# A change to a kernel

A Trainium2 kernel in raw Bass. Each change is traced through the code before it is run; then its result is given, and at the end why.

## The inputs

From the reference program:

~~~python
kernel_name = 'mk_vit_tower_cls_d1_tok_img256_r4_dd69ae'
~~~

The reference program's inputs, by name, type and shape:

~~~text
x: float32 [16, 3, 64, 64]
cls_tok: float32 [1, 1, 64]
L0_tok_ln1_g: float32 [192]
L0_tok_ln1_b: float32 [192]
L0_tok_W1: float32 [192, 64]
L0_tok_b1: float32 [64]
L0_tok_ln2_g: float32 [64]
L0_tok_ln2_b: float32 [64]
L0_tok_Wp1: float32 [64, 64]
L0_tok_bp1: float32 [64]
L0_tok_lnp_g: float32 [64]
L0_tok_lnp_b: float32 [64]
L0_tok_Wp2: float32 [64, 64]
L0_tok_bp2: float32 [64]
L0_attn_Wq: float32 [64, 64]
L0_attn_Wk: float32 [64, 64]
L0_attn_Wv: float32 [64, 64]
L0_attn_bias_table: float32 [1023, 8]
L0_attn_ln_gamma: float32 [64]
L0_attn_ln_beta: float32 [64]
L0_ffn_attention_mask: float32 [8, 1, 1, 1024]
L0_ffn_wr: float32 [64, 1]
L0_ffn_br: float32 [1]
L0_ffn_w1: float32 [64, 256]
L0_ffn_b1: float32 [256]
L0_ffn_w2: float32 [256, 64]
L0_ffn_b2: float32 [64]
~~~

## The kernel

This version passes the check below. Parts that the changes do not touch are left out, as marked.

~~~python
from contextlib import ExitStack
import numpy as np
import concourse.bass as bass
from concourse import mybir
F32 = mybir.dt.float32
I32 = mybir.dt.int32
ALU = mybir.AluOpType
ACT = mybir.ActivationFunctionType
AX = mybir.AxisListType.X
B, J, E, H, D = 16, 64, 64, 8, 8
NP = B // 2
S = 3 * J + 1
PF = 192
PK = PF // 2
NT = 8
HID = 256
U = S + 2 * J
KEEP = int(0.5 * S) - 1
ROUNDS = (KEEP + 7) // 8
G = 4
GC = 2 * S
BT = (5, 3, 4, 2)
CB = (6, 7, 5, 3)
RB = (0, 1, 4, 2)
UB = (0, 1, 4)
MB = (2, 0, 1, 4)
KB, QB = (4, 6), (7, 5)
HB = (0, 5)
PVB = (0, 1, 2, 0)
TABLE = [(0, 0), (0, 1), (1, 0), (1, 1)]
TABLE_AT = (0, 2, 3, 4)
LN_EXP = "natural_log_exp_and_others"
EPS = 1e-5
CONST = [("ident", 128), ("cent", 128), ("same_head", 128), ("headmask", 8), ("half", 2), ("twice_ident", 64),
         ("same_image", 128)]
TOKW = [("wp1", 64), ("wp2", 64), ("g2", 1), ("b2", 1), ("g3", 1), ("b3", 1), ("bp2", 1),
        ("a_gamma", 1), ("a_beta", 1), ("ffn_b2", 1), ("wp2_bd", 128)]
ATTW = [("wq_bd", 128), ("wk_bd", 128), ("wv_bd", 128), ("wv", 64), ("wv_pair", 128)]
FFNW = [("ffn_w1", 256), ("ffn_w2", 128), ("ffn_b1", 2), ("wr_rows", NP * B)]
def columns(fields):
    at, out = 0, {}
    for name, n in fields:
        out[name] = (at, at + n)
        at += n
    return out, at
def bc(ap, axis, n):
    shape = list(ap.shape)
    return ap.unsqueeze(axis).broadcast_to(shape[:axis] + [n] + shape[axis:])
def build(nc, patches_tm, patches_fm, w1_pack, const, rows, tokw, attw, ffnw, toeplitz, table_cls,
          pick, br, out):
    with ExitStack() as ctx:
        def sb(name, *shape):
            return ctx.enter_context(nc.sbuf_tensor(name, list(shape), F32))
        def sem(name):
            return ctx.enter_context(nc.semaphore(name))
        bank = [ctx.enter_context(nc.psum_tensor(f"bank{i}", [128, 512], F32)) for i in range(8)]
# ... lines 57 to 60 left out
        row = sb("row", 128, 5 * E)
        tkw = sb("tkw", 128, columns(TOKW)[1])
        atw = sb("atw", 128, columns(ATTW)[1])
        ffw = sb("ffw", 128, columns(FFNW)[1])
        toep = sb("toep", 128, 4, U)
        tcls = sb("tcls", 128, 2, H)
        sel16 = sb("sel16", B, NP, 128)
        br16 = sb("br16", B, 1)
        def view(tile, fields, name):
            a, b = columns(fields)[0][name]
            return tile[:, a:b]
        ident, cent = view(cst, CONST, "ident"), view(cst, CONST, "cent")
        half, same_image = view(cst, CONST, "half"), view(cst, CONST, "same_image")
        w1 = w1p[:, 0:2 * E].rearrange("p (c f) -> p c f", c=2)
# ... lines 75 to 121 left out
        k_h = sb("k_h", 128, H, NP * J)
# ... lines 123 to 157 left out
        zq = sb("zq", 128, G, GC)
        rstd = sb("rstd", 128, G, GC)
        zr = sb("zr", 128, G, 2, S)
        h2 = sb("h2", 128, G, 2, S)
        x2 = sb("x2", 128, G, GC)
        xh = sb("xh", 128, G, GC)
        gl = k_h[:, :, :].rearrange("p h n -> p (h n)")[:, 0:4 * GC].rearrange("p (a n) -> p a n", a=4)
        w16 = sb("w16", B, S)
        cur = sb("cur", B, 2, S)
        top8 = sb("top8", B, ROUNDS, 8)
        gt = sb("gt", B, S)
        ngt = sb("ngt", B, 1)
        eq = sb("eq", B, S)
        cum = sb("cum", B, S)
        zero16 = sb("zero16", B, S)
        left = sb("left", B, 1)
        tie = sb("tie", B, S)
        chosen = sb("chosen", B, S)
        mw = sb("mw", B, S)
        yb = zz[:, :, :, :].rearrange("p g a q -> p g (a q)")
        yw = zr[:, :, :, :].rearrange("p g a q -> p g (a q)")
        res = zq
        names = """
            in_tm0 in_tm1 in_tokw in_attw in_toep in_ffnw in_pick res01_ready res23_ready out_done
            set_pool fold1_ready rT_ready xclsT_ready xT_ready xT1_ready xTm_ready kT_ready
            kh1_ready cfac_ready cls_qkv cterm_ready tb0_ready tb_ready x2_ready xh_ready yw_ready
            in_w1 in_fm0 in_rows in_fm1 in_const ln_done st_v_ready rs1 crc_ready csq_ready y_ready
            sq_y yT_psum yT_ready ss_y rs2 css_ready rs_c z_ready sq_z ss_z rs3 zn_psum h1_ready
            ss_h rs4 x_psum k_psum q_psum q_ready kh0_ready scls_psum scls_ready ein_ready eT_psum
            e_ready tb_psum pv_psum eT_ready ecin_ready ec_ready pvT_psum pvT_ready v_psum vx_ready
            hf_psum hbias_ready hb_ready vt_psum vT_ready cq_in_ready cq_e_ready zc_psum hc_psum
            zq_ready hq_ready zvar_psum hvar_psum zrs_ready hrs_ready f2_psum yb_ready f1_psum
            gl_ready gw_ready colmean_ready gwc_ready gwf_ready st_ready st_d_ready c_raw_ready
            cr_ready y_proj ys_ready wg_ready wp2s_ready wg_bd_ready wp2c_ready z_psum zs_ready
            xcls_ready zn_ready xclsT_psum hbc_ready cls_psum qm_ready h_psum hs_ready crs_ready cr2_ready sq_h xn_ready
            q2_ready cq_psum cq_cc_ready cq_mx cq_s_ready cq_v_ready cq_den_ready cq_n_ready
            cq_r_ready cq_o_ready s_psum mx0_ready mx_ready den_ready rden_ready o_ready rsum_psum
            vx2_ready bT_psum zz_ready zr_ready h2_ready w16_psum w16_ready top_ready rep_ready
            gt_ready eq_ready cum_ready chosen_ready mw_ready mwb_psum
        """.split()
        s = {n: sem(n) for n in names}
        block = ctx.enter_context(nc.Block())
        @block.sync
        def _(sp):
            sp.dma_start(w1p[:, :], w1_pack).then_inc(s["in_w1"], 16)
            sp.dma_start(ptm[:, 0:4, :], patches_tm[:, 0:4, :]).then_inc(s["in_tm0"], 16)
            sp.dma_start(ptm[:, 4:8, :], patches_tm[:, 4:8, :]).then_inc(s["in_tm1"], 16)
            sp.dma_start(tkw[:, :], tokw).then_inc(s["in_tokw"], 16)
            sp.dma_start(atw[:, :], attw).then_inc(s["in_attw"], 16)
            sp.dma_start(toep[:, :, :], toeplitz).then_inc(s["in_toep"], 16)
            sp.dma_start(tcls[:, :, :], table_cls).then_inc(s["in_toep"], 16)
            sp.dma_start(ffw[:, :], ffnw).then_inc(s["in_ffnw"], 16)
            sp.dma_start(sel16[:, :, :], pick).then_inc(s["in_pick"], 16)
            sp.dma_start(br16[:, :], br.unsqueeze(0).broadcast_to([B, 1])).then_inc(s["in_pick"], 16)
            for i, g in enumerate((0, 2, 1, 3)):
                sp.wait_ge(s["res01_ready" if g < 2 else "res23_ready"], i // 2 + 1)
                sp.dma_start(out[:, g, :], res[:, g, :]).then_inc(s["out_done"], 16)
            sp.wait_ge(s["out_done"], 16 * G)
        @block.gpsimd
        def _(pool):
            pool.memset(eps[:, :], EPS).then_inc(s["set_pool"], 1)
            pool.memset(inv_pf[:, :], 1.0 / PF).then_inc(s["set_pool"], 1)
            pool.memset(ones_row[:, :], 1.0).then_inc(s["set_pool"], 1)
            pool.memset(wg_bd[:, :], 0.0).then_inc(s["set_pool"], 1)
            pool.memset(wp2c_bd[:, :], 0.0).then_inc(s["set_pool"], 1)
            pool.memset(zero16[:, :], 0.0).then_inc(s["set_pool"], 1)
            pool.memset(q_bd[:, :, :], 0.0).then_inc(s["set_pool"], 1)
            pool.memset(vx[:, :, :, :, :], 0.0).then_inc(s["set_pool"], 1)
            pool.memset(o[:, :, :, :, :, :].rearrange("p a t b h d -> p (a t b h d)"), 0.0)\
                .then_inc(s["set_pool"], 1)
            pool.wait_ge(s["set_pool"], 9)
            for h in range(2):
                pool.memset(vx[64 * h:64 * h + 64, :, :, h::2, 8:9].rearrange("p a b c d -> p (a b) (c d)"),
                            1.0).then_inc(s["set_pool"], 1)
            pool.wait_ge(s["set_pool"], 11)
            pool.wait_ge(s["in_toep"], 32)
            pool.tensor_tensor(fold1[:, :, :], toep[:, :, 0:S], toep[:, :, J:J + S], ALU.add)\
                .then_inc(s["fold1_ready"], 1)
            pool.wait_ge(s["fold1_ready"], 1)
            pool.tensor_tensor(fold[:, :, :], fold1[:, :, :], toep[:, :, 2 * J:2 * J + S], ALU.add)\
                .then_inc(s["fold1_ready"], 1)
            pool.wait_ge(s["fold1_ready"], 2)
            pool.tensor_copy(rT[:, :, 0:S - 1], fold[:, :, 1:S]).then_inc(s["rT_ready"], 1)
            pool.tensor_copy(rT[:, :, S - 1:S], fold[:, :, 0:1]).then_inc(s["rT_ready"], 1)
            pool.wait_ge(s["xclsT_ready"], 1)
            for a in range(2):
                pool.wait_ge(s["xT_ready" if a == 0 else "xT1_ready"], 1)
                pool.tensor_scalar(xTm[:, 4 * a:4 * a + 4, :], xT[:, 4 * a:4 * a + 4, :], xclsT[:, 0:1], None,
                                   ALU.subtract).then_inc(s["xTm_ready"], 1)
            pool.wait_ge(s["kT_ready"], 2)
            for h in range(4):
                pool.tensor_scalar(k_h[:, h, 256:512], kT[:, 256:512], view(cst, CONST, "headmask")[:, h:h + 1],
                                   None, ALU.mult).then_inc(s["kh1_ready"], 1)
            pool.wait_ge(s["cfac_ready"], 2)
            pool.wait_ge(s["cls_qkv"], 3)
            for t, n in ((0, 128), (1, J + 1)):
                pool.tensor_tensor(cterm[0:n, t, :, :], vcls[0:n, :].rearrange("p (h d) -> p h d", h=H),
                                   bc(cfac[0:n, t, :], 2, D), ALU.mult).then_inc(s["cterm_ready"], 1)
            pool.wait_ge(s["cterm_ready"], 2)
            for t in range(2):
                rows_t = 128 if t == 0 else J + 1
                for g in range(2):
                    pool.wait_ge(s["tb0_ready"], 2 * t + g + 1)
                    pool.tensor_tensor(
                        tb[0:rows_t, t, 8 * g:8 * g + 8, :], tb[0:rows_t, t, 8 * g:8 * g + 8, :],
                        bc(cterm[0:rows_t, t].rearrange("p h d -> p (h d)"), 1, 8), ALU.add)\
                        .then_inc(s["tb_ready"], 1)
            pool.wait_ge(s["cq_e_ready"], 2)
            pool.wait_ge(s["vT_ready"], 1)
            pool.tensor_tensor(cq_v[:, :, :], cq_e[:, :, :], vT[:, :, :], ALU.mult).then_inc(s["cq_v_ready"], 1)
            for g in range(G):
                pool.wait_ge(s["x2_ready"], g + 1)
                pool.tensor_tensor(xh[:, g, :], x2[:, g, :], h2[:, g].rearrange("p a q -> p (a q)"),
                                   ALU.add).then_inc(s["xh_ready"], 1)
            pool.wait_ge(s["xh_ready"], 2)
            for g in range(2):
                pool.wait_ge(s["yw_ready"], g + 1)
                pool.tensor_tensor(res[:, g, :], yw[:, g, :], xh[:, g, :], ALU.add).then_inc(s["res01_ready"], 1)
        @block.scalar
        def _(act):
            act.dma_start(pfm[:, :, 0:512], patches_fm[:, :, 0:512]).then_inc(s["in_fm0"], 16)
            act.dma_start(row[:, :], rows.unsqueeze(0).broadcast_to([128, 5 * E])).then_inc(s["in_rows"], 16)
            act.dma_start(pfm[:, :, 512:1024], patches_fm[:, :, 512:1024]).then_inc(s["in_fm1"], 16)
            act.dma_start(cst[:, :], const).then_inc(s["in_const"], 16)
            act.preload_act_table_set(LN_EXP)
            lns = [0]
            def inverse_std(dst, mid, src, scale, done):
                act.activation(mid, src, ACT.Ln, bias=eps[:, :], scale=scale).then_inc(s["ln_done"], 1)
                lns[0] += 1
                act.wait_ge(s["ln_done"], lns[0])
                return act.activation(dst, mid, ACT.Exp, scale=-0.5).then_inc(s[done], 1)
            act.wait_ge(s["set_pool"], 1)
            act.wait_ge(s["st_v_ready"], 1)
            inverse_std(rs[:, 0, :], lnv[:, 0, :], st_v[:, :], 1.0 / PF, "rs1")
# ... lines 292 to 327 left out
            def keys_queries(a):
                act.wait_ge(s["k_psum"], a + 1)
                act.activation(kT[:, 256 * a:256 * a + 256], bank[KB[a]][:, 0:256], ACT.Copy)\
                    .then_inc(s["kT_ready"], 1)
                act.wait_ge(s["q_psum"], a + 1)
                act.activation(q_bd[0:64, 4 * a:4 * a + 4, 0:64],
                               bank[QB[a]][0:64, 0:256].rearrange("p (a j) -> p a j", a=4),
                               ACT.Copy, scale=E ** -0.5).then_inc(s["q_ready"], 1)
            def head_keys(a, heads):
                act.wait_ge(s["kT_ready"], a + 1)
                for h in heads:
                    act.activation(k_h[:, h, 256 * a:256 * a + 256], kT[:, 256 * a:256 * a + 256], ACT.Copy,
                                   scale=view(cst, CONST, "headmask")[:, h:h + 1])\
                        .then_inc(s["kh0_ready" if a == 0 else "kh1_ready"], 1)
            def class_scores_out(a):
                act.wait_ge(s["scls_psum"], a + 1)
                act.activation(s_cls[:, 4 * a:4 * a + 4, :],
                               bank[2][:, 32 * a:32 * a + 32].rearrange("p (a h) -> p a h", a=4), ACT.Copy)\
                    .then_inc(s["scls_ready"], 1)
            def exps(p):
                act.wait_ge(s["ein_ready"], p + 1)
                if p >= 2:
                    act.wait_ge(s["eT_psum"], p - 1)
                act.activation(e[:, p % 2, :], e_in[:, p % 2].rearrange("p h k -> p (h k)"), ACT.Exp)\
                    .then_inc(s["e_ready"], 1)
            def table_out(t, g):
                n = 2 * t + g
                rows_t = 128 if t == 0 else J + 1
                act.wait_ge(s["tb_psum"], n + 1)
                act.activation(tb[0:rows_t, t, 8 * g:8 * g + 8, :],
                               bank[5][0:rows_t, :].rearrange("p (a f) -> p a f", a=8), ACT.Copy)\
                    .then_inc(s["tb0_ready"], 1)
            def weights_out(p):
                act.wait_ge(s["eT_psum"], p + 1)
                if p >= 2:
                    act.wait_ge(s["pv_psum"], p - 1)
                act.activation(eT[:, p % 2].rearrange("p a n -> p (a n)"), bank[6 + p % 2][:, :], ACT.Copy)\
                    .then_inc(s["eT_ready"], 1)
            def class_key_exp(g):
                act.wait_ge(s["ecin_ready"], g + 1)
                act.activation(ec[:, 2 * g:2 * g + 2, :], ec_in[:, 2 * g:2 * g + 2, :], ACT.Exp)\
                    .then_inc(s["ec_ready"], 1)
            def softmax_part_out(g):
                act.wait_ge(s["pvT_psum"], g + 1)
                act.activation(pvT[:, 2 * g:2 * g + 2, :],
                               bank[1][:, 128 * g:128 * g + 128].rearrange("p (a j) -> p a j", a=2), ACT.Copy)\
                    .then_inc(s["pvT_ready"], 1)
# ... lines 375 to 379 left out
            act.wait_ge(s["v_psum"], 1)
            act.wait_ge(s["set_pool"], 8)
            act.activation(vx[0:64, :, :, 0::2, 0:D].rearrange("p a b t d -> p (a b) t d"),
                           bank[0][0:64, :].rearrange("p (a t d) -> p a t d", t=2, d=D), ACT.Copy)\
# ... lines 384 to 390 left out
            act.activation(hb[:, :, 0:J], bank[1][:, :].rearrange("p (a j) -> p a j", a=NP), ACT.Identity,
                           bias=hbias[:, :]).then_inc(s["hb_ready"], 1)
            table_out(*TABLE[0])
            for p in range(2, NP):
# ... lines 395 to 413 left out
            def squares(name, g):
                act.wait_ge(s["zc_psum" if name == "z" else "hc_psum"], g + 1)
                act.activation(zq[:, g, :], bank[CB[g]][:, 0:GC], ACT.Square)\
                    .then_inc(s["zq_ready" if name == "z" else "hq_ready"], 1)
            def inverse_stds(name, g):
                act.wait_ge(s["zvar_psum" if name == "z" else "hvar_psum"], g + 1)
                inverse_std(rstd[:, g, :], rstd[:, g, :], bank[RB[g]][:, 0:GC], 1.0 / E,
                            "zrs_ready" if name == "z" else "hrs_ready")
# ... lines 422 to 435 left out
            squares("h", 3)
            inverse_stds("h", 2)
            inverse_stds("h", 3)
            act.preload_act_table(ACT.Gelu_apprx_tanh)
            b1 = view(ffw, FFNW, "ffn_b1")
            def ffn_out(g):
                act.wait_ge(s["f2_psum"], 4 * g + 4)
                act.activation(yb[:, g, :], bank[CB[g]][:, 0:GC], ACT.Identity, bias=view(tkw, TOKW, "ffn_b2"))\
                    .then_inc(s["yb_ready"], 1)
            for n in range(4 * G):
                act.wait_ge(s["f1_psum"], n + 1)
                if n >= 4:
                    act.wait_ge(s["f2_psum"], n - 3)
                act.activation(gl[:, n % 4, :], bank[UB[n % 3]][:, 0:GC], ACT.Gelu_apprx_tanh,
                               bias=b1[:, n % 2:n % 2 + 1]).then_inc(s["gl_ready"], 1)
                if n >= 7 and n % 4 == 3:
                    ffn_out(n // 4 - 1)
            ffn_out(G - 1)
        @block.vector
        def _(dve):
            dve.wait_ge(s["in_w1"], 16)
            for c in range(2):
                dve.tensor_scalar(gw[:, c, :], w1[:, c, :], w1p[:, 2 * E + c:2 * E + c + 1], None, ALU.mult)\
# ... lines 459 to 467 left out
            for t in range(NT):
                dve.wait_ge(s["in_tm0" if t < 4 else "in_tm1"], 16)
                dve.bn_stats(st[:, t, :], ptm[:, t, :]).then_inc(s["st_ready"], 1)
            dve.wait_ge(s["st_ready"], NT)
# ... lines 472 to 482 left out
            def centre_rows(r, k):
                dve.tensor_reduce(crs[:, r], cr[:, r, :], AX, ALU.add).then_inc(s["crs_ready"], 1)
                dve.wait_ge(s["crs_ready"], k + 1)
                dve.scalar_tensor_tensor(crc[:, r, :], bc(crs[:, r], 2, E), -1.0 / E, cr[:, r, :],
                                         ALU.mult, ALU.add).then_inc(s["crc_ready"], 1)
# ... lines 488 to 491 left out
            for a in range(2):
                t = slice(4 * a, 4 * a + 4)
                dve.wait_ge(s["y_proj"], a + 1)
                dve.tensor_tensor(ys[:, t, :], bank[2 + a][:, 0:256].rearrange("p (t f) -> p t f", t=4),
                                  bc(rs[:, 0, t], 2, E), ALU.mult).then_inc(s["ys_ready"], 1)
                dve.wait_ge(s["ys_ready"], a + 1)
                dve.tensor_tensor(y[:, t, :], ys[:, t, :], bc(crc[:, 0, :], 1, 4), ALU.add)\
                    .then_inc(s["y_ready"], 1)
            dve.wait_ge(s["cr2_ready"], 1)
            centre_rows(slice(2, 4), 1)
            dve.wait_ge(s["in_tokw"], 16)
            dve.tensor_scalar(wg[:, :], view(tkw, TOKW, "wp1"), view(tkw, TOKW, "g2"), None, ALU.mult)\
                .then_inc(s["wg_ready"], 1)
            dve.tensor_reduce(wp2s[:, :], view(tkw, TOKW, "wp2"), AX, ALU.add).then_inc(s["wp2s_ready"], 1)
            dve.wait_ge(s["wg_ready"], 1)
            dve.tensor_reduce(wgs[:, :], wg[:, :], AX, ALU.add).then_inc(s["wg_ready"], 1)
            dve.wait_ge(s["wg_ready"], 2)
            dve.wait_ge(s["set_pool"], 5)
            for i in range(2):
                r = slice(64 * i, 64 * i + 64)
# ... lines 512 to 588 left out
            def queries(a):
                dve.wait_ge(s["q_psum"], a + 1)
                dve.tensor_scalar(q_bd[64:128, 4 * a:4 * a + 4, 64:128],
                                  bank[QB[a]][64:128, 0:256].rearrange("p (a j) -> p a j", a=4),
                                  E ** -0.5, None, ALU.mult).then_inc(s["q2_ready"], 1)
            def head_keys(a, heads):
                dve.wait_ge(s["kT_ready"], a + 1)
                for h in heads:
                    dve.tensor_scalar(k_h[:, h, 256 * a:256 * a + 256], kT[:, 256 * a:256 * a + 256],
                                      view(cst, CONST, "headmask")[:, h:h + 1], None, ALU.mult)\
                        .then_inc(s["kh0_ready" if a == 0 else "kh1_ready"], 1)
# ... lines 600 to 619 left out
            def class_query_end():
                dve.wait_ge(s["cq_v_ready"], 1)
                dve.tensor_reduce(cq_n[:, :], cq_v[:, :, :], AX, ALU.add).then_inc(s["cq_n_ready"], 1)
                dve.wait_ge(s["cq_r_ready"], 1)
                dve.wait_ge(s["cq_n_ready"], 1)
                dve.tensor_tensor(cq_o[:, :], cq_n[:, :], cq_r[:, :], ALU.mult).then_inc(s["cq_o_ready"], 1)
# ... lines 626 to 636 left out
            def class_key(g):
                ps = slice(2 * g, 2 * g + 2)
                dve.tensor_tensor(ec_in[:, ps, :], s_cls[:, ps, :], mx[:, ps, :], ALU.subtract)\
                    .then_inc(s["ecin_ready"], 1)
# ... lines 641 to 664 left out
            dve.wait_ge(s["v_psum"], 1)
            dve.wait_ge(s["set_pool"], 8)
            dve.tensor_copy(vx[64:128, :, :, 1::2, 0:D].rearrange("p a b t d -> p (a b) t d"),
                            bank[0][64:128, :].rearrange("p (a t d) -> p a t d", t=2, d=D))\
                .then_inc(s["vx2_ready"], 1)
            head_keys(1, (4, 5))
            class_key(0)
# ... lines 672 to 686 left out
            def add_parts(g):
                dve.wait_ge(s["pvT_ready"], g + 1)
                dve.wait_ge(s["bT_psum"], g + 1)
                src = bank[BT[g]][:, 0:GC].rearrange("p (a q) -> p a q", a=2)
                for a in range(2):
                    dve.tensor_tensor(zz[:, g, a, 0:3 * J].rearrange("p (c j) -> p c j", c=3),
                                      src[:, a, 0:3 * J].rearrange("p (c j) -> p c j", c=3),
                                      bc(pvT[:, 2 * g + a, :], 1, 3), ALU.add).then_inc(s["zz_ready"], 1)
                dve.tensor_tensor(zz[:, g, :, S - 1], src[:, :, S - 1], cq_o[:, 2 * g:2 * g + 2], ALU.add)\
                    .then_inc(s["zz_ready"], 1)
            dve.wait_ge(s["cq_o_ready"], 1)
            add_parts(0)
# ... lines 699 to 703 left out
            def residual(g):
                dve.wait_ge(s["zrs_ready"], g + 1)
                dve.scalar_tensor_tensor(zr[:, g].rearrange("p a q -> p (a q)"), bank[CB[g]][:, 0:GC],
                                         view(tkw, TOKW, "a_gamma"), rstd[:, g, :], ALU.mult, ALU.mult)\
                    .then_inc(s["zr_ready"], 1)
                dve.wait_ge(s["zr_ready"], g + 1)
                for i in range(2):
                    dve.tensor_tensor(h2[:, g, i, 0:3 * J].rearrange("p (c j) -> p c j", c=3),
                                      zr[:, g, i, 0:3 * J].rearrange("p (c j) -> p c j", c=3),
                                      bc(hb[:, 2 * g + i, 0:J], 1, 3), ALU.add).then_inc(s["h2_ready"], 1)
                dve.tensor_tensor(h2[:, g, :, S - 1], zr[:, g, :, S - 1], hb[:, 2 * g:2 * g + 2, J], ALU.add)\
                    .then_inc(s["h2_ready"], 1)
            def norm(g):
                dve.wait_ge(s["hrs_ready"], g + 1)
                dve.tensor_tensor(x2[:, g, :], bank[CB[g]][:, 0:GC], rstd[:, g, :], ALU.mult)\
                    .then_inc(s["x2_ready"], 1)
            residual(0)
            residual(1)
            residual(2)
            residual(3)
            norm(0)
            norm(1)
            norm(2)
            norm(3)
            dve.wait_ge(s["w16_psum"], 1)
            dve.wait_ge(s["in_pick"], 32)
            dve.tensor_scalar(w16[:, 1:S], bank[2][0:B, 0:S - 1], br16[:, :], None, ALU.add)\
                .then_inc(s["w16_ready"], 1)
            dve.tensor_scalar(w16[:, 0:1], bank[2][0:B, S - 1:S], br16[:, :], None, ALU.add)\
                .then_inc(s["w16_ready"], 1)
            dve.wait_ge(s["w16_ready"], 2)
            for r in range(ROUNDS):
                src = w16[:, :] if r == 0 else cur[:, r % 2, :]
                dve.max(top8[:, r, :], src).then_inc(s["top_ready"], 1)
                dve.wait_ge(s["top_ready"], r + 1)
                if r < ROUNDS - 1:
                    dve.match_replace(cur[:, (r + 1) % 2, :], top8[:, r, :], src, -3.0e38)\
                        .then_inc(s["rep_ready"], 1)
                    dve.wait_ge(s["rep_ready"], r + 1)
            last = top8[:, ROUNDS - 1, (KEEP - 1) % 8:(KEEP - 1) % 8 + 1]
            dve.tensor_scalar(gt[:, :], w16[:, :], last, None, ALU.is_gt, ALU.add, accum_out=ngt[:, :])\
                .then_inc(s["gt_ready"], 1)
            dve.tensor_scalar(eq[:, :], w16[:, :], last, None, ALU.is_equal).then_inc(s["eq_ready"], 1)
            dve.wait_ge(s["gt_ready"], 1)
            dve.tensor_scalar(left[:, :], ngt[:, :], -1.0, float(KEEP), ALU.mult, ALU.add)\
                .then_inc(s["gt_ready"], 1)
            dve.wait_ge(s["eq_ready"], 1)
            dve.tensor_tensor_scan(cum[:, :], eq[:, :], zero16[:, :], 0.0, ALU.add, ALU.add)\
                .then_inc(s["cum_ready"], 1)
            dve.wait_ge(s["cum_ready"], 1)
            dve.wait_ge(s["gt_ready"], 2)
            dve.scalar_tensor_tensor(tie[:, :], cum[:, :], left[:, :], eq[:, :], ALU.is_le, ALU.mult)\
                .then_inc(s["chosen_ready"], 1)
            dve.wait_ge(s["chosen_ready"], 1)
            dve.tensor_tensor(chosen[:, :], tie[:, :], gt[:, :], ALU.add).then_inc(s["chosen_ready"], 1)
            dve.wait_ge(s["chosen_ready"], 2)
            dve.tensor_tensor(mw[:, 0:S - 1], chosen[:, 1:S], w16[:, 1:S], ALU.mult).then_inc(s["mw_ready"], 1)
            dve.tensor_tensor(mw[:, S - 1:S], chosen[:, 0:1], w16[:, 0:1], ALU.mult).then_inc(s["mw_ready"], 1)
            for g in range(G):
                dve.wait_ge(s["yb_ready"], g + 1)
                dve.wait_ge(s["mwb_psum"], g + 1)
                dve.tensor_tensor(yw[:, g, :], yb[:, g, :], bank[MB[g]][:, 0:GC], ALU.mult)\
                    .then_inc(s["yw_ready"], 1)
            dve.wait_ge(s["xh_ready"], G)
            for g in range(2, G):
                dve.wait_ge(s["yw_ready"], g + 1)
                dve.tensor_tensor(res[:, g, :], yw[:, g, :], xh[:, g, :], ALU.add).then_inc(s["res23_ready"], 1)
        @block.tensor
        def _(pe):
            pe.wait_ge(s["set_pool"], 1)
            def keep_busy(free, columns):
                for at in range(0, columns, 128):
                    pe.matmul(bank[free][:, 0:128], eps[:, :].broadcast_to([128, 128]),
                              eps[:, :].broadcast_to([128, 128]), start=True, stop=True)
            keep_busy(7, 768)
            pe.wait_ge(s["set_pool"], 3)
            pe.wait_ge(s["gw_ready"], 2)
            for c in range(2):
# ... lines 782 to 785 left out
            for t in range(NT):
                pe.wait_ge(s["in_fm0" if t < 4 else "in_fm1"], 16)
                for c in range(2):
                    last = pe.matmul(bank[2 + t // 4][:, 64 * (t % 4):64 * (t % 4) + 64],
# ... lines 790 to 793 left out
                if t == 3:
                    for c in range(2):
                        pe.matmul(bank[1][:, 0:E], w1p[:, 2 * E + 2 + c:2 * E + 3 + c].broadcast_to([PK, 128]),
                                  w1[:, c, :], start=(c == 0), stop=(c == 1))
                    pe.wait_ge(s["in_tokw"], 16)
                    pe.matmul(bank[1][:, E:2 * E], view(tkw, TOKW, "b2")[0:64, :].broadcast_to([64, 128]),
                              view(tkw, TOKW, "wp1")[0:64, :], start=True, stop=True).then_inc(s["c_raw_ready"], 1)
            pe.wait_ge(s["in_const"], 16)
            for a in range(2):
# ... lines 803 to 833 left out
            pe.wait_ge(s["xclsT_ready"], 1)
            pe.wait_ge(s["in_attw"], 16)
            for i, w in enumerate(("wq_bd", "wk_bd")):
                pe.matmul(bank[2][:, i:i + 1], view(atw, ATTW, w), xclsT[:, :], start=True, stop=True)
# ... lines 838 to 886 left out
            def values():
                pe.wait_ge(s["xTm_ready"], 2)
                for p in range(NP):
                    for i in range(2):
                        last = pe.matmul(bank[0][64 * i:64 * i + 64, 64 * p:64 * p + 64], xTm[:, p, :],
                                         view(atw, ATTW, "wv_pair")[:, 64 * i:64 * i + 64], start=True, stop=True)
                last.then_inc(s["v_psum"], 1)
# ... lines 894 to 901 left out
            def scores(p):
                if p >= 2:
                    pe.wait_ge(s["ein_ready"], p - 1)
                pe.matmul(bank[3 + p % 2][:, :], q_bd[:, p, :], k_h[:, :, 64 * p:64 * p + 64],
                          start=True, stop=True).then_inc(s["s_psum"], 1)
# ... lines 907 to 962 left out
            pe.wait_ge(s["vx_ready"], 1)
            pe.wait_ge(s["vx2_ready"], 1)
            pe.wait_ge(s["set_pool"], 11)
            for p in range(NP):
                turn(p)
# ... lines 968 to 997 left out
            def centre(name, g):
                if name == "z":
                    pe.wait_ge(s["zz_ready"], 3 * g + 3)
                    src = zz[:, g].rearrange("p a q -> p (a q)")
                else:
                    pe.wait_ge(s["h2_ready"], 3 * g + 3)
                    src = h2[:, g].rearrange("p a q -> p (a q)")
                pe.matmul(bank[CB[g]][:, 0:GC], cent, src, start=True, stop=True)\
                    .then_inc(s["zc_psum" if name == "z" else "hc_psum"], 1)
            def variance(name, g):
                pe.wait_ge(s["zq_ready" if name == "z" else "hq_ready"], g + 1)
                pe.matmul(bank[RB[g]][:, 0:GC], same_image, zq[:, g, :], start=True, stop=True)\
                    .then_inc(s["zvar_psum" if name == "z" else "hvar_psum"], 1)
            centre("z", 0)
            softmax_turn(3)
# ... lines 1013 to 1022 left out
            variance("h", 0)
            centre("h", 2)
            variance("h", 1)
            centre("h", 3)
            variance("h", 2)
            variance("h", 3)
            def up(n):
                g, t, c = n // 4, (n // 2) % 2, n % 2
                pe.wait_ge(s["x2_ready"], g + 1)
                if n < 3:
                    pe.wait_ge(s["hrs_ready"], n + 1)
                else:
                    pe.wait_ge(s["gl_ready"], n - 2)
                r = slice(64 * t, 64 * t + 64)
                pe.matmul(bank[UB[n % 3]][:, 0:GC],
                          view(ffw, FFNW, "ffn_w1")[r, 128 * c:128 * c + 128], x2[r, g, :],
                          start=True, stop=True).then_inc(s["f1_psum"], 1)
            def down(n):
                g, t, c = n // 4, (n // 2) % 2, n % 2
                pe.wait_ge(s["gl_ready"], n + 1)
                pe.matmul(bank[CB[g]][64 * t:64 * t + 64, 0:GC], view(ffw, FFNW, "ffn_w2")[:, 64 * c:64 * c + 64],
                          gl[:, n % 4, :], start=(c == 0), stop=(c == 1)).then_inc(s["f2_psum"], 1)
            def route(pairs):
                for p in pairs:
                    pe.wait_ge(s["x2_ready"], p // 2 + 1)
                    last = pe.matmul(bank[2][0:B, 0:S], view(ffw, FFNW, "wr_rows")[:, B * p:B * p + B],
                                     x2[:, p // 2, S * (p % 2):S * (p % 2) + S],
                                     start=(p == 0), stop=(p == NP - 1))
                return last
            pe.wait_ge(s["in_ffnw"], 16)
            up(0)
            up(1)
            up(2)
            pe.wait_ge(s["hrs_ready"], 4)
            route(range(NP)).then_inc(s["w16_psum"], 1)
            for n in range(3, 4 * G):
                up(n)
                down(n - 3)
            for n in range(4 * G - 3, 4 * G):
                down(n)
            pe.wait_ge(s["mw_ready"], 2)
            pe.wait_ge(s["in_pick"], 32)
            for g in range(G):
                if g == 1:
                    pe.wait_ge(s["gl_ready"], 4 * G)
                for a in range(2):
                    last = pe.matmul(bank[MB[g]][:, S * a:S * a + S], sel16[:, 2 * g + a, :], mw[:, :],
                                     start=True, stop=True)
                last.then_inc(s["mwb_psum"], 1)
def _lay_out(x, cls_tok, w):
    P = 8
    pt = x.reshape(4, 2, 2, 3, P, P, P, P)
    pt = pt.transpose(1, 4, 6, 0, 2, 5, 7, 3)
    ptm = np.ascontiguousarray(pt).reshape(128, NT, PF)
    pfm = np.ascontiguousarray(ptm.transpose(2, 1, 0).reshape(2, PK, NT * 128).transpose(1, 0, 2))
    col = lambda a: a.reshape(2, PK).T
    w1_pack = np.concatenate([w["L0_tok_W1"].reshape(2, PK, E).transpose(1, 0, 2).reshape(PK, 2 * E),
                              col(w["L0_tok_ln1_g"]), col(w["L0_tok_ln1_b"])], axis=1)
    twice = lambda a: np.concatenate([a.reshape(E, -1)] * 2, axis=0)
    def diag(a):
        out = np.zeros((128, 2 * a.shape[1]), np.float32)
        out[0:64, 0:a.shape[1]] = a
        out[64:128, a.shape[1]:] = a
        return out
    const = {"ident": np.eye(128), "cent": np.kron(np.eye(2), np.eye(64) - 1.0 / 64),
             "same_head": np.kron(np.eye(16), np.ones((8, 8))),
             "headmask": np.tile(np.kron(np.eye(8), np.ones((8, 1))), (2, 1)),
             "half": np.kron(np.eye(2), np.ones((64, 1))), "twice_ident": np.tile(np.eye(64), (2, 1)),
             "same_image": np.kron(np.eye(2), np.ones((64, 64)))}
    tokw = {"wp1": twice(w["L0_tok_Wp1"]), "wp2": twice(w["L0_tok_Wp2"]), "g2": twice(w["L0_tok_ln2_g"]),
            "b2": twice(w["L0_tok_ln2_b"]), "g3": twice(w["L0_tok_lnp_g"]), "b3": twice(w["L0_tok_lnp_b"]),
            "bp2": twice(w["L0_tok_bp2"]), "a_gamma": twice(w["L0_attn_ln_gamma"]),
            "a_beta": twice(w["L0_attn_ln_beta"]), "ffn_b2": twice(w["L0_ffn_b2"]),
            "wp2_bd": diag(w["L0_tok_Wp2"])}
    wv_pair = np.zeros((2, E, 2, 4, 2, D), np.float32)
    for t in range(2):
        wv_pair[t, :, :, :, t, :] = w["L0_attn_Wv"].T.reshape(E, 4, 2, D).transpose(0, 2, 1, 3)
    wv_pair = wv_pair.reshape(128, 128)
    wr_rows = np.zeros((2, E, NP, B), np.float32)
    for b in range(B):
        wr_rows[b % 2, :, b // 2, b] = w["L0_ffn_wr"][:, 0]
    wr_rows = wr_rows.reshape(128, NP * B)
    attw = {"wq_bd": diag(w["L0_attn_Wq"].T), "wk_bd": diag(w["L0_attn_Wk"].T),
            "wv_bd": diag(w["L0_attn_Wv"].T), "wv": twice(w["L0_attn_Wv"].T), "wv_pair": wv_pair}
    ffnw = {"ffn_w1": twice(w["L0_ffn_w1"]),
            "ffn_w2": w["L0_ffn_w2"].reshape(2, 128, E).transpose(1, 0, 2).reshape(128, 2 * E),
            "ffn_b1": w["L0_ffn_b1"].reshape(2, 128).T, "wr_rows": wr_rows}
    pack = lambda fields, d: np.concatenate([d[n] for n, _ in fields], axis=1).astype(np.float32)
    rows = np.concatenate([w["L0_tok_b1"], w["L0_tok_bp1"], w["L0_tok_bp2"], cls_tok.reshape(-1),
                           cls_tok.reshape(-1)])
    table = w["L0_attn_bias_table"]
    at = np.arange(U)[None, :] + (J - 1) - np.arange(J)[:, None]
    toep = table[at].reshape(J, U, 4, 2).transpose(3, 0, 2, 1).reshape(128, 4, U)
    tc = np.zeros((2, 128, H), np.float32)
    tc[0] = table[S:S + 128]
    tc[1, 0:J] = table[S + 128:S + 3 * J]
    tc[1, J] = table[S - 1]
    pick = np.kron(np.eye(B), np.ones((1, 64))).reshape(B, NP, 128)
    return {"patches_tm": ptm, "patches_fm": pfm, "w1_pack": w1_pack, "const": pack(CONST, const),
            "rows": rows, "tokw": pack(TOKW, tokw), "attw": pack(ATTW, attw), "ffnw": pack(FFNW, ffnw),
            "toeplitz": toep, "table_cls": tc.transpose(1, 0, 2), "pick": pick.astype(np.float32),
            "br": w["L0_ffn_br"]}
def kernel(**inputs):
    import concourse.bacc as bacc
    from concourse.bass_utils import run_bass_kernel_spmd
    w = {k: np.asarray(v) for k, v in inputs.items()}
    arrays = {k: np.ascontiguousarray(v) for k, v in _lay_out(w["x"], w["cls_tok"], w).items()}
    nc = bacc.Bacc("TRN2", target_bir_lowering=False, num_devices=1)
    args = {k: nc.dram_tensor(k, a.shape, F32, kind="ExternalInput").ap() for k, a in arrays.items()}
    out = nc.dram_tensor("out", (128, G, GC), F32, kind="ExternalOutput").ap()
    build(nc, out=out, **args)
    got = run_bass_kernel_spmd(nc, [arrays], core_ids=[0]).results[0]["out"]
    got = got.reshape(2, E, NP, S).transpose(2, 0, 3, 1).reshape(B, S, E)
    return np.concatenate([got[:, S - 1:], got[:, :S - 1]], axis=1)
~~~

## The check

Each version is built for the chip and then run in the instruction-level simulator with its race detector on. The run must end, and the outputs must be finite and agree with the reference within bounds. A version can fail by a data race, a semaphore race, a deadlock, NaN or inf, wrong values, a read of memory that it has not written, or a refusal by the build. The simulator fills memory that was never written with NaN and refuses most reads of bytes that still belong to an earlier tile. The race detector takes semaphore waits and drains, with what follows from them, as order. Queue order serves between TensorE's matmuls and transposes, except in the row-tile case below; on another engine it does not order a compute instruction's write after an earlier compute instruction's read, whatever the distance. It also counts as data races, when nothing orders them, two engines on one PSUM bank and 32-partition quadrant, reads included; two matmuls from different row tiles of one tiling mode into one bank and quadrant; and two Pool instructions in which different Q7 cores both read or both write the same 16 partitions, the cores being counted from each operand's start partition. A wait on an engine's compute instruction covers its earlier compute instructions. Most reads of SBUF or PSUM bytes last written under another tensor's name are refused, padding included.

## Change 1, to the kernel above

~~~diff
--- before.py
+++ after.py
@@ -22,8 +22,12 @@
 BT = (5, 3, 4, 2)
 CB = (6, 7, 5, 3)
 RB = (0, 1, 4, 2)
-UB = (0, 1, 4)
-MB = (2, 0, 1, 4)
+UB = ((1, 4), (2, 3))
+WB = 0
+FB = (6, 7, 5, 0)
+MB = (1, 4, 2, 3)
+PAIRS = 2 * G
+SLOTS = 3
 KB, QB = (4, 6), (7, 5)
 HB = (0, 5)
 PVB = (0, 1, 2, 0)
@@ -36,18 +40,20 @@
 TOKW = [("wp1", 64), ("wp2", 64), ("g2", 1), ("b2", 1), ("g3", 1), ("b3", 1), ("bp2", 1),
         ("a_gamma", 1), ("a_beta", 1), ("ffn_b2", 1), ("wp2_bd", 128)]
 ATTW = [("wq_bd", 128), ("wk_bd", 128), ("wv_bd", 128), ("wv", 64), ("wv_pair", 128)]
-FFNW = [("ffn_w1", 256), ("ffn_w2", 128), ("ffn_b1", 2), ("wr_rows", NP * B)]
+FFNW = [("ffn_w1", 256), ("ffn_w2", 128), ("ffn_b1", 2), ("wr_rows", NP * 32)]
 def columns(fields):
     at, out = 0, {}
     for name, n in fields:
         out[name] = (at, at + n)
         at += n
     return out, at
+def row_of(p):
+    return 32 * (p % 4) + 2 * (p // 4)
 def bc(ap, axis, n):
     shape = list(ap.shape)
     return ap.unsqueeze(axis).broadcast_to(shape[:axis] + [n] + shape[axis:])
 def build(nc, patches_tm, patches_fm, w1_pack, const, rows, tokw, attw, ffnw, toeplitz, table_cls,
-          pick, br, out):
+          br, out):
     with ExitStack() as ctx:
         def sb(name, *shape):
             return ctx.enter_context(nc.sbuf_tensor(name, list(shape), F32))
@@ -64,8 +70,7 @@
         ffw = sb("ffw", 128, columns(FFNW)[1])
         toep = sb("toep", 128, 4, U)
         tcls = sb("tcls", 128, 2, H)
-        sel16 = sb("sel16", B, NP, 128)
-        br16 = sb("br16", B, 1)
+        br_col = sb("br_col", 128, 1)
         def view(tile, fields, name):
             a, b = columns(fields)[0][name]
             return tile[:, a:b]
@@ -161,24 +166,25 @@
         h2 = sb("h2", 128, G, 2, S)
         x2 = sb("x2", 128, G, GC)
         xh = sb("xh", 128, G, GC)
-        gl = k_h[:, :, :].rearrange("p h n -> p (h n)")[:, 0:4 * GC].rearrange("p (a n) -> p a n", a=4)
-        w16 = sb("w16", B, S)
-        cur = sb("cur", B, 2, S)
-        top8 = sb("top8", B, ROUNDS, 8)
-        gt = sb("gt", B, S)
-        ngt = sb("ngt", B, 1)
-        eq = sb("eq", B, S)
-        cum = sb("cum", B, S)
-        zero16 = sb("zero16", B, S)
-        left = sb("left", B, 1)
-        tie = sb("tie", B, S)
-        chosen = sb("chosen", B, S)
-        mw = sb("mw", B, S)
+        gl = k_h[:, :, :].rearrange("p h n -> p (h n)")[:, 0:2 * SLOTS * GC]\
+            .rearrange("p (a n) -> p a n", a=2 * SLOTS)
+        wts = sb("wts", 128, S)
+        cur = sb("cur", 128, 2, S)
+        top8 = sb("top8", 128, ROUNDS, 8)
+        gt = sb("gt", 128, S)
+        ngt = sb("ngt", 128, 1)
+        eq = sb("eq", 128, S)
+        cum = sb("cum", 128, S)
+        zeros = sb("zeros", 128, S)
+        left = sb("left", 128, 1)
+        tie = sb("tie", 128, S)
+        chosen = sb("chosen", 128, S)
+        mw = sb("mw", 128, S)
         yb = zz[:, :, :, :].rearrange("p g a q -> p g (a q)")
         yw = zr[:, :, :, :].rearrange("p g a q -> p g (a q)")
         res = zq
         names = """
-            in_tm0 in_tm1 in_tokw in_attw in_toep in_ffnw in_pick res01_ready res23_ready out_done
+            in_tm0 in_tm1 in_tokw in_attw in_toep in_ffnw in_br res01_ready res23_ready out_done
             set_pool fold1_ready rT_ready xclsT_ready xT_ready xT1_ready xTm_ready kT_ready
             kh1_ready cfac_ready cls_qkv cterm_ready tb0_ready tb_ready x2_ready xh_ready yw_ready
             in_w1 in_fm0 in_rows in_fm1 in_const ln_done st_v_ready rs1 crc_ready csq_ready y_ready
@@ -192,7 +198,7 @@
             xcls_ready zn_ready xclsT_psum hbc_ready cls_psum qm_ready h_psum hs_ready crs_ready cr2_ready sq_h xn_ready
             q2_ready cq_psum cq_cc_ready cq_mx cq_s_ready cq_v_ready cq_den_ready cq_n_ready
             cq_r_ready cq_o_ready s_psum mx0_ready mx_ready den_ready rden_ready o_ready rsum_psum
-            vx2_ready bT_psum zz_ready zr_ready h2_ready w16_psum w16_ready top_ready rep_ready
+            vx2_ready bT_psum zz_ready zr_ready h2_ready wts_psum wts_ready top_ready rep_ready
             gt_ready eq_ready cum_ready chosen_ready mw_ready mwb_psum
         """.split()
         s = {n: sem(n) for n in names}
@@ -207,8 +213,7 @@
             sp.dma_start(toep[:, :, :], toeplitz).then_inc(s["in_toep"], 16)
             sp.dma_start(tcls[:, :, :], table_cls).then_inc(s["in_toep"], 16)
             sp.dma_start(ffw[:, :], ffnw).then_inc(s["in_ffnw"], 16)
-            sp.dma_start(sel16[:, :, :], pick).then_inc(s["in_pick"], 16)
-            sp.dma_start(br16[:, :], br.unsqueeze(0).broadcast_to([B, 1])).then_inc(s["in_pick"], 16)
+            sp.dma_start(br_col[:, :], br.unsqueeze(0).broadcast_to([128, 1])).then_inc(s["in_br"], 16)
             for i, g in enumerate((0, 2, 1, 3)):
                 sp.wait_ge(s["res01_ready" if g < 2 else "res23_ready"], i // 2 + 1)
                 sp.dma_start(out[:, g, :], res[:, g, :]).then_inc(s["out_done"], 16)
@@ -220,7 +225,7 @@
             pool.memset(ones_row[:, :], 1.0).then_inc(s["set_pool"], 1)
             pool.memset(wg_bd[:, :], 0.0).then_inc(s["set_pool"], 1)
             pool.memset(wp2c_bd[:, :], 0.0).then_inc(s["set_pool"], 1)
-            pool.memset(zero16[:, :], 0.0).then_inc(s["set_pool"], 1)
+            pool.memset(zeros[:, :], 0.0).then_inc(s["set_pool"], 1)
             pool.memset(q_bd[:, :, :], 0.0).then_inc(s["set_pool"], 1)
             pool.memset(vx[:, :, :, :, :], 0.0).then_inc(s["set_pool"], 1)
             pool.memset(o[:, :, :, :, :, :].rearrange("p a t b h d -> p (a t b h d)"), 0.0)\
@@ -439,17 +444,18 @@
             act.preload_act_table(ACT.Gelu_apprx_tanh)
             b1 = view(ffw, FFNW, "ffn_b1")
             def ffn_out(g):
-                act.wait_ge(s["f2_psum"], 4 * g + 4)
-                act.activation(yb[:, g, :], bank[CB[g]][:, 0:GC], ACT.Identity, bias=view(tkw, TOKW, "ffn_b2"))\
+                act.wait_ge(s["f2_psum"], 2 * g + 2)
+                act.activation(yb[:, g, :], bank[FB[g]][:, 0:GC], ACT.Identity, bias=view(tkw, TOKW, "ffn_b2"))\
                     .then_inc(s["yb_ready"], 1)
-            for n in range(4 * G):
-                act.wait_ge(s["f1_psum"], n + 1)
-                if n >= 4:
-                    act.wait_ge(s["f2_psum"], n - 3)
-                act.activation(gl[:, n % 4, :], bank[UB[n % 3]][:, 0:GC], ACT.Gelu_apprx_tanh,
-                               bias=b1[:, n % 2:n % 2 + 1]).then_inc(s["gl_ready"], 1)
-                if n >= 7 and n % 4 == 3:
-                    ffn_out(n // 4 - 1)
+            for m in range(PAIRS):
+                act.wait_ge(s["f1_psum"], m + 1)
+                if m >= SLOTS:
+                    act.wait_ge(s["f2_psum"], m - SLOTS + 1)
+                for t in range(2):
+                    act.activation(gl[:, 2 * (m % SLOTS) + t, :], bank[UB[m % 2][t]][:, 0:GC], ACT.Gelu_apprx_tanh,
+                                   bias=b1[:, m % 2:m % 2 + 1]).then_inc(s["gl_ready"], 1)
+                if m >= 3 and m % 2:
+                    ffn_out((m - 3) // 2)
             ffn_out(G - 1)
         @block.vector
         def _(dve):
@@ -725,15 +731,15 @@
             norm(1)
             norm(2)
             norm(3)
-            dve.wait_ge(s["w16_psum"], 1)
-            dve.wait_ge(s["in_pick"], 32)
-            dve.tensor_scalar(w16[:, 1:S], bank[2][0:B, 0:S - 1], br16[:, :], None, ALU.add)\
-                .then_inc(s["w16_ready"], 1)
-            dve.tensor_scalar(w16[:, 0:1], bank[2][0:B, S - 1:S], br16[:, :], None, ALU.add)\
-                .then_inc(s["w16_ready"], 1)
-            dve.wait_ge(s["w16_ready"], 2)
+            dve.wait_ge(s["wts_psum"], 1)
+            dve.wait_ge(s["in_br"], 16)
+            dve.tensor_scalar(wts[:, 1:S], bank[WB][:, 0:S - 1], br_col[:, :], None, ALU.add)\
+                .then_inc(s["wts_ready"], 1)
+            dve.tensor_scalar(wts[:, 0:1], bank[WB][:, S - 1:S], br_col[:, :], None, ALU.add)\
+                .then_inc(s["wts_ready"], 1)
+            dve.wait_ge(s["wts_ready"], 2)
             for r in range(ROUNDS):
-                src = w16[:, :] if r == 0 else cur[:, r % 2, :]
+                src = wts[:, :] if r == 0 else cur[:, r % 2, :]
                 dve.max(top8[:, r, :], src).then_inc(s["top_ready"], 1)
                 dve.wait_ge(s["top_ready"], r + 1)
                 if r < ROUNDS - 1:
@@ -741,14 +747,14 @@
                         .then_inc(s["rep_ready"], 1)
                     dve.wait_ge(s["rep_ready"], r + 1)
             last = top8[:, ROUNDS - 1, (KEEP - 1) % 8:(KEEP - 1) % 8 + 1]
-            dve.tensor_scalar(gt[:, :], w16[:, :], last, None, ALU.is_gt, ALU.add, accum_out=ngt[:, :])\
+            dve.tensor_scalar(gt[:, :], wts[:, :], last, None, ALU.is_gt, ALU.add, accum_out=ngt[:, :])\
                 .then_inc(s["gt_ready"], 1)
-            dve.tensor_scalar(eq[:, :], w16[:, :], last, None, ALU.is_equal).then_inc(s["eq_ready"], 1)
+            dve.tensor_scalar(eq[:, :], wts[:, :], last, None, ALU.is_equal).then_inc(s["eq_ready"], 1)
             dve.wait_ge(s["gt_ready"], 1)
             dve.tensor_scalar(left[:, :], ngt[:, :], -1.0, float(KEEP), ALU.mult, ALU.add)\
                 .then_inc(s["gt_ready"], 1)
             dve.wait_ge(s["eq_ready"], 1)
-            dve.tensor_tensor_scan(cum[:, :], eq[:, :], zero16[:, :], 0.0, ALU.add, ALU.add)\
+            dve.tensor_tensor_scan(cum[:, :], eq[:, :], zeros[:, :], 0.0, ALU.add, ALU.add)\
                 .then_inc(s["cum_ready"], 1)
             dve.wait_ge(s["cum_ready"], 1)
             dve.wait_ge(s["gt_ready"], 2)
@@ -757,8 +763,8 @@
             dve.wait_ge(s["chosen_ready"], 1)
             dve.tensor_tensor(chosen[:, :], tie[:, :], gt[:, :], ALU.add).then_inc(s["chosen_ready"], 1)
             dve.wait_ge(s["chosen_ready"], 2)
-            dve.tensor_tensor(mw[:, 0:S - 1], chosen[:, 1:S], w16[:, 1:S], ALU.mult).then_inc(s["mw_ready"], 1)
-            dve.tensor_tensor(mw[:, S - 1:S], chosen[:, 0:1], w16[:, 0:1], ALU.mult).then_inc(s["mw_ready"], 1)
+            dve.tensor_tensor(mw[:, 0:S - 1], chosen[:, 1:S], wts[:, 1:S], ALU.mult).then_inc(s["mw_ready"], 1)
+            dve.tensor_tensor(mw[:, S - 1:S], chosen[:, 0:1], wts[:, 0:1], ALU.mult).then_inc(s["mw_ready"], 1)
             for g in range(G):
                 dve.wait_ge(s["yb_ready"], g + 1)
                 dve.wait_ge(s["mwb_psum"], g + 1)
@@ -1026,47 +1032,61 @@
             centre("h", 3)
             variance("h", 2)
             variance("h", 3)
-            def up(n):
-                g, t, c = n // 4, (n // 2) % 2, n % 2
+            def up(m):
+                g, c = m // 2, m % 2
                 pe.wait_ge(s["x2_ready"], g + 1)
-                if n < 3:
-                    pe.wait_ge(s["hrs_ready"], n + 1)
+                if m == 0:
+                    pe.wait_ge(s["hrs_ready"], 3)
+                elif m == 1:
+                    pe.wait_ge(s["hrs_ready"], 4)
+                    pe.wait_ge(s["x2_ready"], 4)
                 else:
-                    pe.wait_ge(s["gl_ready"], n - 2)
-                r = slice(64 * t, 64 * t + 64)
-                pe.matmul(bank[UB[n % 3]][:, 0:GC],
-                          view(ffw, FFNW, "ffn_w1")[r, 128 * c:128 * c + 128], x2[r, g, :],
-                          start=True, stop=True).then_inc(s["f1_psum"], 1)
-            def down(n):
-                g, t, c = n // 4, (n // 2) % 2, n % 2
-                pe.wait_ge(s["gl_ready"], n + 1)
-                pe.matmul(bank[CB[g]][64 * t:64 * t + 64, 0:GC], view(ffw, FFNW, "ffn_w2")[:, 64 * c:64 * c + 64],
-                          gl[:, n % 4, :], start=(c == 0), stop=(c == 1)).then_inc(s["f2_psum"], 1)
-            def route(pairs):
-                for p in pairs:
-                    pe.wait_ge(s["x2_ready"], p // 2 + 1)
-                    last = pe.matmul(bank[2][0:B, 0:S], view(ffw, FFNW, "wr_rows")[:, B * p:B * p + B],
-                                     x2[:, p // 2, S * (p % 2):S * (p % 2) + S],
-                                     start=(p == 0), stop=(p == NP - 1))
+                    pe.wait_ge(s["gl_ready"], 2 * (m - 1))
+                for t in range(2):
+                    r = slice(64 * t, 64 * t + 64)
+                    last = pe.matmul(bank[UB[m % 2][t]][:, 0:GC],
+                                     view(ffw, FFNW, "ffn_w1")[r, 128 * c:128 * c + 128], x2[r, g, :],
+                                     start=True, stop=True)
+                last.then_inc(s["f1_psum"], 1)
+            def down(m):
+                g, c = m // 2, m % 2
+                pe.wait_ge(s["gl_ready"], 2 * m + 2)
+                if m == 2 * (G - 1):
+                    pe.wait_ge(s["wts_ready"], 2)
+                for t in range(2):
+                    last = pe.matmul(bank[FB[g]][64 * t:64 * t + 64, 0:GC],
+                                     view(ffw, FFNW, "ffn_w2")[:, 64 * c:64 * c + 64],
+                                     gl[:, 2 * (m % SLOTS) + t, :], start=(c == 0), stop=(c == 1))
+                last.then_inc(s["f2_psum"], 1)
+            def route(g):
+                pe.wait_ge(s["x2_ready"], g + 1)
+                for p in (2 * g, 2 * g + 1):
+                    r = slice(32 * (p % 4), 32 * (p % 4) + 32)
+                    last = pe.matmul(bank[WB][r, 0:S], view(ffw, FFNW, "wr_rows")[:, 32 * p:32 * p + 32],
+                                     x2[:, g, S * (p % 2):S * (p % 2) + S], start=(p < 4), stop=(p >= 4))
                 return last
             pe.wait_ge(s["in_ffnw"], 16)
+            pe.wait_ge(s["hrs_ready"], 1)
+            route(0)
             up(0)
+            route(1)
+            route(2)
+            route(3).then_inc(s["wts_psum"], 1)
             up(1)
-            up(2)
-            pe.wait_ge(s["hrs_ready"], 4)
-            route(range(NP)).then_inc(s["w16_psum"], 1)
-            for n in range(3, 4 * G):
-                up(n)
-                down(n - 3)
-            for n in range(4 * G - 3, 4 * G):
-                down(n)
+            for m in range(2, PAIRS):
+                up(m)
+                down(m - 2)
+            down(PAIRS - 2)
+            down(PAIRS - 1)
             pe.wait_ge(s["mw_ready"], 2)
-            pe.wait_ge(s["in_pick"], 32)
             for g in range(G):
-                if g == 1:
+                if g == 0:
+                    pe.wait_ge(s["gl_ready"], 4 * G - 2)
+                if g == 2:
                     pe.wait_ge(s["gl_ready"], 4 * G)
                 for a in range(2):
-                    last = pe.matmul(bank[MB[g]][:, S * a:S * a + S], sel16[:, 2 * g + a, :], mw[:, :],
+                    r = row_of(2 * g + a)
+                    last = pe.matmul(bank[MB[g]][:, S * a:S * a + S], bc(ident[:, r:r + 2], 2, 64), mw[:, :],
                                      start=True, stop=True)
                 last.then_inc(s["mwb_psum"], 1)
 def _lay_out(x, cls_tok, w):
@@ -1098,10 +1118,10 @@
     for t in range(2):
         wv_pair[t, :, :, :, t, :] = w["L0_attn_Wv"].T.reshape(E, 4, 2, D).transpose(0, 2, 1, 3)
     wv_pair = wv_pair.reshape(128, 128)
-    wr_rows = np.zeros((2, E, NP, B), np.float32)
+    wr_rows = np.zeros((2, E, NP, 32), np.float32)
     for b in range(B):
-        wr_rows[b % 2, :, b // 2, b] = w["L0_ffn_wr"][:, 0]
-    wr_rows = wr_rows.reshape(128, NP * B)
+        wr_rows[b % 2, :, b // 2, row_of(b // 2) % 32 + b % 2] = w["L0_ffn_wr"][:, 0]
+    wr_rows = wr_rows.reshape(128, NP * 32)
     attw = {"wq_bd": diag(w["L0_attn_Wq"].T), "wk_bd": diag(w["L0_attn_Wk"].T),
             "wv_bd": diag(w["L0_attn_Wv"].T), "wv": twice(w["L0_attn_Wv"].T), "wv_pair": wv_pair}
     ffnw = {"ffn_w1": twice(w["L0_ffn_w1"]),
@@ -1117,10 +1137,9 @@
     tc[0] = table[S:S + 128]
     tc[1, 0:J] = table[S + 128:S + 3 * J]
     tc[1, J] = table[S - 1]
-    pick = np.kron(np.eye(B), np.ones((1, 64))).reshape(B, NP, 128)
     return {"patches_tm": ptm, "patches_fm": pfm, "w1_pack": w1_pack, "const": pack(CONST, const),
             "rows": rows, "tokw": pack(TOKW, tokw), "attw": pack(ATTW, attw), "ffnw": pack(FFNW, ffnw),
-            "toeplitz": toep, "table_cls": tc.transpose(1, 0, 2), "pick": pick.astype(np.float32),
+            "toeplitz": toep, "table_cls": tc.transpose(1, 0, 2),
             "br": w["L0_ffn_br"]}
 def kernel(**inputs):
     import concourse.bacc as bacc
~~~

### Trace

1. The diff, in order.
   - Constants: `UB = ((1, 4), (2, 3))`, `WB = 0`, `FB = (6, 7, 5, 0)`, `MB = (1, 4, 2, 3)`, `SLOTS = 3`, `PAIRS = 8`.
   - `wr_rows` widens from 128 to 256 columns; `row_of` is added and `pick` dropped.
   - `br_col` and 128-partition routing tiles replace the 16-partition ones; `gl` takes six slots of `k_h`.
   - SP loads `br_col` on `in_br`; Pool memsets `zeros`.
   - ACT works in pairs, with two `gl_ready` per pair, and `ffn_out` reads `FB`.
   - DVE selects on 128 rows from `bank[WB]`.
   - PE has new `up`, `down`, `route` and mask matmuls.
   - `_lay_out` repacks `wr_rows`.

2. Space. `sel16` gave back 8*128*4 = 4096 bytes per partition and `ffw` grew by 512. The routing tiles already cost their bytes on every partition. For `gl`, 6*386 = 2316 floats fit in `k_h`'s 8*512 = 4096. Total use shrinks.

3. Does `gl` overwrite `k_h` too early? ACT's first write follows `f1_psum` >= 1, an increment on a PE matmul issued after all `scores(p)` matmuls. A wait on PE covers those earlier reads. Both names are views of one tensor, and each `gl` slot is fully rewritten before `down` reads it. Closed.

4. Early PE banks. `route(0)` writes bank 0 = `RB[0]`, which ACT's Ln for h, g=0 reads. `hrs_ready` >= 1 is raised by the Exp that waited for that Ln.
   - `up(0)` writes banks 1 and 4 = `RB[1]`, `RB[2]`; `hrs_ready` >= 3 covers both.
   - `up(1)` writes bank 2 = `RB[3]` (`hrs_ready` >= 4) and bank 3 = `CB[3]`, read by `norm(3)` (`x2_ready` >= 4). The ACT Square on bank 3 precedes the fourth `hrs_ready`.
   - No bank is written while still being read.

5. Row tiles: can the two halves of `up` collide? t=0 uses rows 0-63 and only banks 1 and 2; t=1 uses rows 64-127 and only banks 4 and 3. One bank never gets both row tiles. `f1_psum` is raised by the t=1 matmul alone, yet it must cover t=0. The Trainium skill's TensorE page says matmuls start and end in program order, so a single increment on the last is sound, and the check's wait covers earlier instructions.

6. Bank reuse in `up(m)`, m>=2: the wait is `gl_ready` >= 2(m-1). For m=2 that is 2, pair 0's two Gelus, which read banks 1 and 4. For m=5 it is 8, covering pair 3 on banks 2 and 3. For m=7 it is 12, covering pair 5. Exact each time.

7. Slot reuse in `gl`: ACT at m=3 rewrites slots 0 and 1 after `f2_psum` >= 1, that is `down(0)`. At m=7 it needs 5, that is `down(4)`, the last reader of slots 2 and 3. `down(m)` waits for `gl_ready` >= 2m+2, both halves. Bias column `m % 2` agrees with c in `up` and in `down`.

8. Can the pipeline deadlock? PE runs up2, down0, up3, down1, ..., up7, down5, down6, down7.
   - ACT m=3 needs f1 = 4 and f2 = 1; down0 precedes up3. Then `ffn_out(0)` needs f2 = 2, from down1, which needs only gl = 4.
   - up4 needs gl = 6, available from m=2.
   - ACT m=5 needs f2 = 3: down2 follows up4 and needs gl = 6. `ffn_out(1)` needs down3, which needs gl = 8, already issued by then.
   - ACT m=7 needs f2 = 5; down4 follows up6. `ffn_out(2)` needs f2 = 6, from down5 (gl = 12).
   - down6 also needs `wts_ready` 2: DVE gets there after `norm(3)` and `wts_psum`, both upstream. down7 needs gl = 16, and `ffn_out(3)` f2 = 8. No cycle.

9. `down` banks: 6, 7 and 5 were last read by `norm(0..2)`, and PE already waited for `x2_ready` 4 in `up(1)`. Bank 0 (g=3) was read by DVE's two `wts` copies, and `down(6)` waits for both. Each half starts its own two quadrants at c=0 and adds at c=1; nothing else writes that bank between.

10. Does `route` accumulate correctly? For p=0..3, `start=True` covers partitions 32p to 32p+31. For p=4..7, `start=False` returns to the same quadrants. The PSUM page of the Trainium skill keeps the clear to one bank and the quadrants written, so the starts for p=2 and 3 leave the quadrants of p=0 and 1 alone. `up(0)`, issued between, goes to banks 1 and 4. Column starts 0/32/64/96 are listed as legal on the TensorE page. All 128 partitions by 193 columns are written.

11. Row mapping. For b=11, p=5: the weight column is `row_of(5) % 32 + 1` = 3 and the quadrant is 1, so row 35. The mask takes r = `row_of(5)` = 34, and output rows 64-127 select ident column 35. For b=15: p=7, row 99, r = 98. These agree.

12. Unused rows: do they make NaN? They hold zero sums plus `br`, so a row is constant. `max`, `match_replace` with -3.0e38, the comparisons and the scan stay finite however duplicates are replaced. `mw` is then `br` or 0, and ident multiplies it by 0. Both column ranges of `mw` are written on all rows. Finite.

13. DVE details: `zeros` is the sixth Pool memset, and DVE waited earlier for `set_pool` 8. `br_col` is guarded by `in_br` 16, its only increment. Inputs all start at partition 0, and PSUM is a single tensor operand. `cur` and `top8` keep their round-by-round waits.

14. Mask matmuls: `bc(ident[:, r:r+2], 2, 64)` is [128, 2, 64], 128 columns with a step of 0 inside. A step-0 stationary is already used in `keep_busy`; the two-level form is new, and the Trainium skill's SBUF page allows later element steps as long as dim 0 carries the partitions. `ident` was loaded under `in_const`, waited for earlier on PE. Banks 1 and 4 were last read by pair 6 (`gl_ready` 14), banks 2 and 3 by pair 7 (16). Both waits are present, and `a` writes disjoint columns.

15. Tail: DVE's `yw` write into `zr` follows `mwb_psum`, after PE waited on `h2_ready`. `yb` into `zz` follows PE's last `centre("z")` through `f2_psum`. `res` writes into `zq` follow `yw_ready`, hence after `variance`.

16. Weighing: no fault was found. The riskiest new access is `down(6)` writing bank 0 over the routing sums, closed by `pe.wait_ge(s["wts_ready"], 2)`. A small doubt remains over the two-level stationary operand in the builder. Forecast: it is expected to pass.

Verdict before the run: it passes the check (chance of passing: 86 in 100).

### Result

The version was refused by the build.

~~~text
AssertionError: matmul: the stationary operand (lhsT) lowers to [[586, 128], [1, 2], [0, 64]], which must be a [K, M] pattern with exactly one free dimension (got 3 dims including the partition dim); slice or rearrange lhsT so its free dims merge (the compiler back end: "RHS AP can only have one free dimension")
  line 1152, in kernel: build(nc, out=out, **args)
  line 777, in build: @block.tensor
  line 1089, in _: last = pe.matmul(bank[MB[g]][:, S * a:S * a + S], bc(ident[:, r:r + 2], 2, 64), mw[:, :],
~~~

## Trying a fix

The message refuses `bc(ident[:, r:r + 2], 2, 64)` as stationary operand of the mask matmuls: [586, 128] is the partition dimension, [1, 2] the two ident columns and [0, 64] the repeat of each. Steps 1 and 0 do not merge, so two free dimensions remain where a matmul takes one. The change set this off by replacing the loaded `sel16[:, 2 * g + a, :]`; step 14 wrongly let it through. A repair has to give output rows 0-63 ident column r and rows 64-127 column r + 1, each through one free dimension. One matmul per half does so, with `[128, 1]` broadcast to `[128, 64]`, the form `keep_busy` already uses, into a 64-partition output as in `down`. A prepared selector tile would cost space and another wait. The other stationary operands printed in the change are plain column slices.

~~~diff
--- before.py
+++ after.py
@@ -1087,6 +1087,8 @@
                 for a in range(2):
                     r = row_of(2 * g + a)
-                    last = pe.matmul(bank[MB[g]][:, S * a:S * a + S], bc(ident[:, r:r + 2], 2, 64), mw[:, :],
-                                     start=True, stop=True)
+                    for i in range(2):
+                        last = pe.matmul(bank[MB[g]][64 * i:64 * i + 64, S * a:S * a + S],
+                                         ident[:, r + i:r + i + 1].broadcast_to([128, 64]), mw[:, :],
+                                         start=True, stop=True)
                 last.then_inc(s["mwb_psum"], 1)
 def _lay_out(x, cls_tok, w):
~~~

Each stationary operand now lowers to 128 partitions and one step-0 dimension of 64. The halves write disjoint quadrants, contract over all 128 rows and accumulate nothing. Four matmuls per g replace two, but `mwb_psum` still rises once, on the last, which covers the others. No space is added. The remaining risk is a fault of the new routing or waits that the refused build hid from the simulator; the trace found none, so a pass is likely. Chance of passing: 90 in 100.

The patched version passed the check.

The run confirms that the split operand builds, and that the new routing and its waits pass in the simulator; it was not run on a chip. The patch cures the fault and keeps the change, at the price of sixteen mask matmuls in place of eight. "A prepared selector tile would cost space" holds for a new tile only: `k_h` has 4096 - 2316 = 1780 floats free beside `gl`, enough for 1024. No other printed place needs mending.

## Why change 1 failed

The rule comes from the build's message: the stationary operand is a [K, M] pattern with exactly one free dimension, where dims that merge count as one. Two dims with counts above 1 merge only when the outer step equals the inner count times the inner step. Here that would be 64 * 0 = 0, and the outer step is 1. Before the change `sel16[:, 2 * g + a, :]` met the rule: its integer index drops a dimension and leaves 128 columns at step 1.

On a chip. The build refuses this version, so no program exists and nothing reaches a chip.

The trace in hindsight. Step 14 went wrong. It wrote the operand down correctly as "[128, 2, 64], 128 columns with a step of 0 inside" and called the two-level form new, then closed it with the SBUF page's statement on later element steps. That statement is about how an operand's later dims are addressed; the number of free dims of a stationary operand is another question. The precedent cited, `keep_busy`, uses `eps[:, :].broadcast_to([128, 128])`, a single free dim, so it vouches only for a step of 0.

The printed code gave the contrast: the other printed stationary operands are slices with one free dim or one-column broadcasts. Asking whether steps 1 and 0 merge would have shown that this one differs. Step 16 named the doubt, yet ranked `down(6)` on bank 0 as the riskiest access.

Step 5's assignment of row tiles to banks and step 8's 12 for `down(5)` hold, and the patched version relies on both.

To carry over. When a change gives a matmul a new view as its stationary operand, broadcast or not, write out its [step, count] pairs and check that the free dims merge into one; a one-column broadcast at step 0 is no precedent for a two-level pattern.
